# A change to a kernel

A Trainium2 kernel in raw Bass. Each change is traced through the code before it is run; then its result is given, and at the end why.

## The inputs

The reference program's inputs, by name, type and shape:

~~~text
L0_attn_x: float32 [2, 1024, 128]
L0_attn_miu_x: float32 [1, 1, 128]
L0_attn_lambda_: float32 [5, 1, 1, 128]
L0_attn_A_lora: float32 [128, 160]
L0_attn_B_lora: float32 [5, 32, 128]
L0_attn_td_miu: float32 [1, 1, 128]
L0_attn_td_A: float32 [128, 64]
L0_attn_td_B: float32 [64, 128]
L0_attn_u: float32 [2, 64]
L0_attn_Wr: float32 [128, 128]
L0_attn_Wk: float32 [128, 128]
L0_attn_Wv: float32 [128, 128]
L0_attn_Wg: float32 [128, 128]
L0_attn_Wo: float32 [128, 128]
L0_attn_gn_gamma: float32 [128]
L0_attn_gn_beta: float32 [128]
L0_ffn_router_w: float32 [128, 16]
L0_ffn_w1: float32 [16, 128, 256]
L0_ffn_b1: float32 [16, 256]
L0_ffn_w2: float32 [16, 256, 128]
L0_ffn_b2: float32 [16, 128]
L0_c: float32 [2, 128]
L0_wmod: float32 [128, 768]
L1_attn_Wq: float32 [128, 512]
L1_attn_Wk: float32 [128, 512]
L1_attn_Wv: float32 [128, 512]
L1_attn_Wo: float32 [512, 128]
L1_ffn_gate_w: float32 [8, 128]
L1_ffn_w1: float32 [8, 128, 704]
L1_ffn_w2: float32 [8, 704, 128]
L1_ffn_w3: float32 [8, 128, 704]
L1_c: float32 [2, 128]
L1_wmod: float32 [128, 768]
~~~

## The kernel

This version passes the check below. Parts that the changes do not touch are left out, as marked.

~~~python
from contextlib import ExitStack
import numpy as np
import concourse.bass as bass
from concourse import mybir
F32 = mybir.dt.float32
I32 = mybir.dt.int32
U32 = mybir.dt.uint32
ALU = mybir.AluOpType
ACT = mybir.ActivationFunctionType
AX = mybir.AxisListType
P = 128
BATCH, SEQ, C = 2, 1024, 128
CHUNKS = SEQ // P
TILES = BATCH * CHUNKS
LN_EPS = 1e-5
RW_HEADS, RW_DIM = 2, 64
LORA = 32
MIXES = 5
TD_RANK = 64
LEAF = 32
# ... lines 21 to 27 left out
HL_HEADS, HL_DIM = 16, 32
GROUPS = HL_HEADS * HL_DIM // P
HPG = P // HL_DIM
GAMMA = 0.99
E1, E1_LIVE, F1 = 8, 4, 704
# ... lines 33 to 35 left out
ROUTED1 = CHUNKS - 1
# ... lines 37 to 40 left out
PAY = C + 4
MAIN1 = FULL1 * P
EXPERT1 = 2 * F1 + (FULL1 + 1) * C
def shape_constants():
# ... lines 45 to 63 left out
    parts["pair"] = 2 * (row + SEQ * np.repeat(np.arange(BATCH), 2) - P) + np.tile(np.arange(2), BATCH)
# ... lines 65 to 74 left out
CONST_AT, _ = shape_constants()
CONST_COLS = max(b for _, b in CONST_AT.values())
def bass_adaln_stack(nc, t, out):
    ctx = ExitStack()
    with ctx:
        def sb(name, shape, dt=F32):
            return ctx.enter_context(nc.sbuf_tensor(name, shape, dt))
        def sem(name):
            return ctx.enter_context(nc.semaphore(name))
        const = sb("const", [P, CONST_COLS])
        def cst(name):
            a, b = CONST_AT[name]
            return const[:, a:b]
        x_sb = sb("x_sb", [P, TILES, C])
        x_bc = x_sb[:, :, :].rearrange("p (b c) n -> p b c n", b=BATCH)
        eps_pow = sb("eps_pow", [P, 16])
        mod_col = sb("mod_col", [P, 2, 4, BATCH])
        mod_row = sb("mod_row", [P, 2, 2, BATCH, C])
        sbw = sb("sbw", [P, 2, 2, BATCH, C])
        quad = ctx.enter_context(nc.psum_tensor("quad", [P, 4, 512], F32))
        bank = [quad[:, i, :] for i in range(4)]
        bank.append(None)
        pair = ctx.enter_context(nc.psum_tensor("pair", [P, 1024], F32))
        bank[4] = ctx.enter_context(nc.psum_tensor("bank6", [P, 512], F32))
        bank.append(ctx.enter_context(nc.psum_tensor("bank7", [P, 512], F32)))
        W1 = {n: sb(f"hla_w{n}", [P, HL_HEADS * HL_DIM]) for n in "qkv"}
        W1["o"] = sb("hla_wo", [P, GROUPS, C])
        s_w1 = sem("s_w1")
        blank = sb("blank", [P, 2, PAY])
        s_fill = sem("s_fill1")
        t["moe1_slots"] = nc.dram_tensor("moe1_slots", (SLOTS1, PAY), F32, kind="Internal").ap()
        t["moe1_out"] = nc.dram_tensor("moe1_out", (2 * BATCH * SEQ + T1, C), F32, kind="Internal").ap()
        t["moe1_w"] = nc.dram_tensor("moe1_w", (E1_LIVE, P, EXPERT1), F32, kind="Internal").ap()
        t["moe0_slots"] = nc.dram_tensor("moe0_slots", (SLOTS, PAY0), F32, kind="Internal").ap()
        t["moe0_out"] = nc.dram_tensor("moe0_out", (BATCH * SEQ + P, C), F32, kind="Internal").ap()
        s_w2 = sem("s_w2")
        s_w0 = sem("s_w0")
        mv0 = sb("mv0", [P, TILES, 2])
        rstd0 = sb("rstd0", [P, TILES])
        h_pay = sb("h_pay", [P, TILES, PAY0])
# ... lines 115 to 135 stand in the diff
        "miu": ([P, 1], t["miu_col"]),
        "td_miu": ([P, 1], t["td_miu_col"]),
# ... lines 138 to 147 left out
def setup_phase(nc, t, const, x_sb, eps_pow, mod_col, mod_row, sbw, bank, cst, W0T, s_w0, mv, rstd,
                blank):
    with ExitStack() as ctx:
        def sb(name, shape, dt=F32):
            return ctx.enter_context(nc.sbuf_tensor(name, shape, dt))
        def sem(name):
            return nc.alloc_semaphore(name)
# ... lines 155 to 175 left out
        def _(sp):
# ... lines 177 to 187 left out
        def _(pool):
# ... lines 189 to 198 left out
        def _(act):
# ... lines 200 to 202 left out
        def _(dve):
# ... lines 204 to 220 left out
            for layer in range(2):
                dve.wait_ge(s_rows, layer + 1)
                rows = bank[1 + layer][:, :].rearrange("p (g b n) -> p g b n", g=2, b=BATCH)
# ... lines 224 to 235 left out
            for layer in range(2):
                srows = bank[3 + layer][:, :].rearrange("p (k b n) -> p k b n", k=2, b=BATCH)
                dve.tensor_scalar(sbw[:, layer, 0], srows[:, 0], 0.0, None, ALU.add).then_inc(s_clamp, 1)
                dve.tensor_scalar(sbw[:, layer, 1], srows[:, 1], 1.0, None, ALU.add).then_inc(s_clamp, 1)
# ... lines 240 to 242 left out
        def _(pe):
# ... lines 244 to 251 left out
            for layer in range(2):
                for g, part in enumerate((2, 5)):
                    for b in range(BATCH):
                        at = (g * 2 + b) * C
                        pe.matmul(bank[1 + layer][:, at:at + C], silu_c[:, layer, b:b + 1].to_broadcast([P, P]),
                                  wmod[:, layer, part * C:(part + 1) * C], start=True, stop=True)
                for k, part in enumerate((3, 4)):
                    for b in range(BATCH):
                        at = (k * 2 + b) * C
                        last = pe.matmul(bank[3 + layer][:, at:at + C], silu_c[:, layer, b:b + 1].to_broadcast([P, P]),
# ... lines 262 to 268 stand in the diff
        def sem(name):
            return nc.alloc_semaphore(name)
# ... lines 271 to 314 left out
        s_scaled = sem("s_scaled")
# ... lines 316 to 342 left out
        s_gate = sem("s_gate")
# ... lines 344 to 350 left out
        s_nst, s_nrstd, s_nmod = sem("s_nst"), sem("s_nrstd"), sem("s_nmod")
# ... lines 352 to 354 left out
        def halves(a, m):
# ... lines 356 to 360 left out
            return bank[(1, 2, 3, 0, 0)[f]][:, at:at + N]
# ... lines 362 to 367 stand in the diff
            staged = t["moe1_w"].rearrange("e p n -> p e n")
            w1, w3 = t["moe_w1"].rearrange("e p n -> p e n"), t["moe_w3"].rearrange("e p n -> p e n")
            sp.dma_start(staged[:, :, 0:F1], w3).then_inc(s_w2, 16)
            sp.dma_start(staged[:, :, F1:F1 + TAIL1], w1[:, :, MAIN1:F1]).then_inc(s_w2, 16)
            sp.dma_start(staged[:, :, F1 + TAIL1:2 * F1], w1[:, :, 0:MAIN1]).then_inc(s_w2, 16)
            for e in range(E1_LIVE):
                sp.dma_start(t["moe1_w"][e, :, 2 * F1:2 * F1 + MAIN1].rearrange("p (f n) -> p f n", f=FULL1),
                             t["moe_w2"][e, 0:MAIN1, :].rearrange("(f p) n -> p f n", p=P)).then_inc(s_w2, 16)
            sp.dma_start(staged[0:TAIL1, :, 2 * F1 + MAIN1:],
                         t["moe_w2"][:, MAIN1:F1, :].rearrange("e p n -> p e n")).then_inc(s_w2, 16)
            sp.dma_start(staged[TAIL1:P, :, 2 * F1 + MAIN1:],
                         blank[TAIL1:P, 0:1, 0:C].to_broadcast([P - TAIL1, E1_LIVE, C])).then_inc(s_w2, 16)
            slots = t["moe1_slots"].rearrange("(q k p) n -> k p q n", k=2, p=P)
            for k in range(2):
                sp.dma_start(slots[k], blank[:, k:k + 1, :].to_broadcast([P, SLOTS1 // T1, PAY])).then_inc(s_fill, 16)
# ... lines 383 to 397 left out
        def _(dve):
# ... lines 399 to 419 left out
            def gate(n):
# ... lines 421 to 464 left out
            def step(i, q, prepare, tail):
# ... lines 466 to 505 left out
                for k in range(4):
                    rows = slice(k * LEAF, (k + 1) * LEAF)
# ... lines 508 to 519 left out
        def _(pool):
# ... lines 521 to 579 left out
        def _(act):
            act.wait_ge(s_w0, LOADS)
            def modulate(n):
                act.wait_ge(s_xt, n + 1)
                act.wait_ge(s_xn, n * 3 + 1)
                for b in range(BATCH):
                    act.activation(hT[:, b, 1:], bank[1][:, b * P:(b + 1) * P], ACT.Identity,
                                   bias=mod_col[:, 0, 0, b:b + 1], scale=mod_col[:, 0, 1, b:b + 1]).then_inc(s_ht, 1)
            def lora_tanh(n):
                act.wait_ge(s_lora, n + 1)
                act.activation(lh[:, :], bank[1][:, 0:N], ACT.Tanh).then_inc(s_lh, 1)
                rows = slice(3 * LORA, 4 * LORA)
# ... lines 592 to 615 left out
            def scale_heads(n, q):
                act.wait_ge(s_zt, n + 1)
                act.activation(zT[:, :, :], bank[4][:, N:2 * N].rearrange("p (b n) -> p b n", b=BATCH), ACT.Identity,
                               bias=beta[:, 0:1], scale=gamma[:, 0:1]).then_inc(s_z, 1)
# ... lines 620 to 652 left out
        def _(pe):
# ... lines 654 to 664 left out
            def mix(n):
# ... lines 666 to 668 left out
                for f in range(4):
                    rows = slice(f * LORA, (f + 1) * LORA)
                    pe.matmul(mixed(f), b_pad[rows, f, :], lh[rows, :], start=True, stop=True,
                              tile_position=(f * LORA, 0))
                rows = slice(3 * LORA, 4 * LORA)
# ... lines 674 to 700 left out
            def leaf_scores(slot, k_op, r_op):
                for u in range(4):
                    h, b = u // 2, u % 2
                    rows = slice(h * RW_DIM, (h + 1) * RW_DIM)
# ... lines 705 to 722 left out
            def step(i, q, prepare, tail):
# ... lines 724 to 754 left out
                for b in range(BATCH):
                    for k in (0, 2):
                        s0 = b * P + k * LEAF
                        for h in range(RW_HEADS):
                            rows, at = slice(h * RW_DIM, (h + 1) * RW_DIM), (h * BATCH + b) * 256
# ... lines 760 to 762 left out
                for b in range(BATCH):
                    for h in range(RW_HEADS):
                        rows, at = slice(h * RW_DIM, (h + 1) * RW_DIM), (h * BATCH + b) * 256
# ... lines 766 to 795 left out
            def drain(n, q):
                keep_busy(9, 2)
                transpose_heads(n, q)
                keep_busy(3, 2)
# ... lines 800 to 806 stand in the diff
        def sem(name):
            return nc.alloc_semaphore(name)
        GROUP = 4
        NG = TILES // GROUP
        DEPTH = len(bank)
        HALF = DEPTH // 2
# ... lines 813 to 827 stand in the diff
        place = sb("r_place", [P, E0, TILES])
# ... lines 829 to 837 left out
        weights = [sb(f"e_w{k}", [P, W0]) for k in range(DEPTH)]
        xg = [sb(f"e_xg{s}", [P, HALF, PAY0]) for s in range(2)]
        token_of = [sb(f"e_token{s}", [P, HALF], U32) for s in range(2)]
# ... lines 841 to 847 stand in the diff
                                              sem("r_s_step"))
        s_exp, s_slot, s_tile, s_sent = sem("r_s_exp"), sem("r_s_slot"), sem("r_s_tile"), sem("r_s_sent")
        s_x = [sem(f"e_s_x{s}") for s in range(2)]
        s_wt = [sem(f"e_s_wt{k}") for k in range(DEPTH)]
# ... lines 852 to 861 stand in the diff
        def down(k):
            return bank[k][:, 3 * P:4 * P]
        @block.sync
        def _(sp):
            sp.wait_ge(s_zero, 3)
            slots = t["moe0_slots"].rearrange("(q p a) n -> q p (a n)", p=P, a=8)
            for q in range(FILLS):
                sp.dma_start(slots[q], zero[:, :, :].rearrange("p a n -> p (a n)")).then_inc(s_fill, 16)
            def experts_of(i):
                return [sp.value_load(expert[0:1, bass.ds(i * DEPTH + k, 1)], min_val=0, max_val=E0 - 1)
                        for k in range(DEPTH)]
# ... lines 873 to 884 left out
            for i in range(0, ROUNDS - 1):
                experts = experts_of(i + 1)
                for s in range(2):
                    sp.wait_ge(e_xt, i * DEPTH + (s + 1) * HALF)
                    sp.wait_ge(e_tok, i * 2 + s + 1)
                    load_x(s, i + 1)
                    for k in range(s * HALF, (s + 1) * HALF):
                        sp.wait_ge(e_y, i * DEPTH + (k + 1 + DEPTH))
# ... lines 893 to 901 stand in the diff
            pool.tensor_copy(h_pay[:, :, C], cst("token0")).then_inc(s_zero, 1)
            pool.wait_ge(s_zero, 1)
            pool.tensor_copy(zero[:, :, C], cst("spare").to_broadcast([P, 8])).then_inc(s_zero, 1)
            pool.wait_ge(s_zero, 3)
            pool.wait_ge(s_fill, 16 * FILLS)
            pool.wait_ge(s_slot, 1)
            for c in range(TILES):
                pool.indirect_dma_start(out=t["moe0_slots"], out_offset=bass.IndirectOffsetOnAxis(
                    ap=slot[:, c:c + 1], axis=0), in_=h_pay[:, c, :], in_offset=None).then_inc(s_sent, 16)
# ... lines 911 to 917 left out
            for i in range(ROUNDS):
                for s in range(2):
                    pool.wait_ge(e_tok, i * 2 + s + 1)
                    for k in range(HALF):
                        pool.wait_ge(e_y, i * DEPTH + s * HALF + k + 1 + DEPTH)
                        pool.indirect_dma_start(out=t["moe0_out"], out_offset=bass.IndirectOffsetOnAxis(
                            ap=token_of[s][:, k:k + 1], axis=0), in_=yg[s][:, k, :], in_offset=None)\
# ... lines 925 to 942 stand in the diff
                for k in range(DEPTH):
                    act.wait_ge(e_up, i * DEPTH + (k + 1))
# ... lines 945 to 956 stand in the diff
            dve.tensor_copy(lg[:, :, :], bank[4][:, 0:TILES * E0].rearrange("p (c n) -> p c n", c=TILES))\
# ... lines 958 to 967 left out
            dve.tensor_tensor(oh[:, :, :], cst("iota16")[:, :, None].to_broadcast([P, E0, TILES]),
                              idf[:, None, :].to_broadcast([P, E0, TILES]), ALU.is_equal).then_inc(s_oh, 1)
# ... lines 970 to 974 left out
            dve.tensor_tensor(excl[:, :, :], incl[:, :, :], oh[:, :, :], ALU.subtract).then_inc(s_oh, 1)
# ... lines 976 to 1006 left out
            dve.tensor_scalar(weight[:, :], weight[:, :], 1.0, None, ALU.add).then_inc(s_exp, 1)
            dve.wait_ge(s_exp, 2)
            dve.reciprocal(weight[:, :], weight[:, :]).then_inc(s_exp, 1)
            dve.wait_ge(s_exp, 3)
            for i in range(0, ROUNDS):
                def inputs(half):
                    for k in half:
                        dve.wait_ge(e_xt, i * DEPTH + (k + 1))
                        dve.tensor_copy(xgT[k][:, :], tr(k)).then_inc(e_xc, 1)
                def results(half):
                    for k in half:
                        dve.wait_ge(e_down, i * DEPTH + (k + 1))
                        if i:
                            dve.wait_ge(s_out[k // HALF], i * 16 * HALF)
                        dve.tensor_copy(yg[k // HALF][:, k % HALF, :], down(k)).then_inc(e_y, 1)
                first, second = range(HALF), range(HALF, DEPTH)
                inputs(first)
# ... lines 1024 to 1050 stand in the diff
            pe.wait_ge(s_router, 16)
            def logits(g):
                pe.wait_ge(s_ht, g + 1)
                for k in range(GROUP):
                    c = g * GROUP + k
                    last = pe.matmul(bank[4][:, c * E0:(c + 1) * E0], hT[g][:, k, :], router[:, :], start=True,
                                     stop=True)
                return last
            for g in range(NG):
                for k in range(GROUP):
                    last = pe.transpose(bank[g][:, k * P:(k + 1) * P], h_all[:, g * GROUP + k, :], cst("ident"))
                last.then_inc(s_xt, 1)
# ... lines 1063 to 1068 stand in the diff
                      stop=False)
# ... lines 1070 to 1075 stand in the diff
                        pe.wait_ge(s_x[k // HALF], i * 16 + 16)
                        pe.wait_ge(e_y, i * DEPTH + (k + 1))
                        pe.transpose(tr(k), xg[k // HALF][:, k % HALF, 0:C], cst("ident")).then_inc(e_xt, 1)
                def ups(half):
                    for k in half:
                        pe.wait_ge(e_xc, i * DEPTH + (k + 1))
# ... lines 1082 to 1086 left out
                def downs(half):
                    for k in half:
                        pe.wait_ge(e_gelu, i * (2 * DEPTH) + (2 * k + 2))
# ... lines 1090 to 1092 left out
                        pe.matmul(down(k), weights[k][:, W0 - 1:W0].to_broadcast([P, P]), cst("ident"), start=False,
                                  stop=True)\
                            .then_inc(e_down, 1)
                first, second = range(HALF), range(HALF, DEPTH)
                transposes(first)
                ups(first)
                transposes(second)
# ... lines 1100 to 1111 stand in the diff
        def sem(name):
            return nc.alloc_semaphore(name)
        PER = BATCH * GROUPS
        UNITS = CHUNKS * PER
# ... lines 1116 to 1130 left out
        proj, token, left, right = pair[:, 0:512], pair[:, 512:1024], bank[4], bank[5]
        s_zero, s_hT, s_proj, s_qkv = sem("h_s_zero"), sem("h_s_hT"), sem("h_s_proj"), sem("h_s_qkv")
        s_tok, s_kqt, s_ng, s_outc = sem("h_s_tok"), sem("h_s_kqt"), sem("h_s_ng"), sem("h_s_outc")
        s_row, s_mask, s_left, s_gc, s_oc = (sem("h_s_row"), sem("h_s_mask"), sem("h_s_left"), sem("h_s_gc"),
                                             sem("h_s_oc"))
# ... lines 1136 to 1143 stand in the diff
        hn = sb("g_hn", [P, BATCH, C])
        pays = [sb(f"g_pay{q}", [P, BATCH, 2, PAY]) for q in range(2)]
        gprod = sb("g_prod", [P, BATCH, E, C])
# ... lines 1147 to 1150 left out
        oh = sb("g_oh", [P, BATCH, 2, E])
        ohs = sb("g_ohs", [P, BATCH, E])
        cum = sb("g_cum", [P, BATCH, E])
# ... lines 1154 to 1159 left out
        cnt_i = sb("g_cnt_i", [1, E], I32)
        ntile = sb("g_ntile", [1, E])
        ends = sb("g_ends", [1, E])
        le = sb("g_le", [1, TILES1, E])
        ln = sb("g_ln", [1, TILES1, E])
        te = sb("g_te", [1, TILES1])
        bt = sb("g_bt", [1, TILES1])
# ... lines 1167 to 1173 stand in the diff
        r_mx, r_idx, r_idf, r_oh, r_ohs, r_cum = (sem("r1_mx"), sem("r1_idx"), sem("r1_idf"), sem("r1_oh"),
# ... lines 1175 to 1179 left out
        NT, NB = ALL1, 3
# ... lines 1181 to 1187 left out
        token_of = [sb(f"f_token{k}", [P, 2], U32) for k in range(2)]
# ... lines 1189 to 1195 stand in the diff
        f_x = [sem(f"f_s_x{k}") for k in range(NB)]
# ... lines 1197 to 1200 left out
        f_back = [sem(f"f_s_back{b}") for b in range(BATCH)]
        f_sum, f_last, f_out = sem("f_s_sum"), sem("f_s_last"), sem("f_s_out")
        block = ctx.enter_context(nc.Block())
        hT_bc = hT_all[:, :, :].rearrange("p (b c) n -> p b c n", b=BATCH)
        def unit(i, k, d):
            return i + (k + d) // PER, (k + d) % PER
        def live(i, k, d, last=UNITS):
# ... lines 1208 to 1223 left out
        def routed(i, k, at):
# ... lines 1225 to 1227 left out
            return m if 0 <= m < ROUTED1 else None
        def head(h):
            return slice(h * D, (h + 1) * D)
        def block_of(n, f):
            return n * len(F) + f
        def up_bank(n, f):
# ... lines 1234 to 1249 stand in the diff
            pe.sem_inc(s_ng, 3)
# ... lines 1251 to 1254 left out
            def project(i, k):
# ... lines 1256 to 1258 left out
                cols = slice(j * P, (j + 1) * P)
# ... lines 1260 to 1265 stand in the diff
                          stop=True).then_inc(s_proj, 1)
# ... lines 1267 to 1398 left out
            def turn(n):
# ... lines 1400 to 1404 left out
                for k in range(2):
                    rows = xg[n % NB][:, k, 0:C] if n < TILES1 else pays[(CHUNKS - 1) % 2][:, k, 0, 0:C]
# ... lines 1407 to 1446 left out
                up(n, 5)
# ... lines 1448 to 1457 stand in the diff
                    q = unit(i, k, 2)[1]
                    act.wait_ge(s_proj, now + 3)
                    act.activation(qk[q][:, :, :], proj[:, 0:2 * P].rearrange("p (k n) -> p k n", k=2),
# ... lines 1461 to 1466 stand in the diff
                    act.activation(kqt[q][:, :, :], token[:, 0:2 * P].rearrange("p (k n) -> p k n", k=2), ACT.Copy,
                                   scale=GAMMA ** P).then_inc(s_kqt, 1)
                    act.activation(kg[q][:, 0, :], token[:, 0:P], ACT.Copy,
                                   scale=cst("decay_inv")[:, 0:1]).then_inc(s_kqt, 1)
                if live(i, k, -1):
                    q = unit(i, k, -1)[1]
                    act.wait_ge(s_tok, filled(i, k))
                    act.activation(kg[q][:, 1, :], token[:, 2 * P:3 * P], ACT.Copy, scale=-1.0).then_inc(s_ng, 1)
                if k % GROUPS == 2 and live(i, k, -3):
# ... lines 1476 to 1479 left out
                    act.activation(added[b][:, :], token[:, 3 * P:4 * P], ACT.Copy,
                                   scale=cst("decay_out")[:, 0:1]).then_inc(s_outc, 1)
                if live(i, k, 0):
                    act.wait_ge(s_left, now + 1)
                    act.activation(gT[k][:, :], left[:, 0:P], ACT.Copy).then_inc(s_gc, 1)
                if live(i, k, -2):
                    q = unit(i, k, -2)[1]
                    act.wait_ge(s_left, now + 1)
                    act.activation(oT[q][:, :], left[:, P:2 * P], ACT.Copy).then_inc(s_oc, 1)
# ... lines 1489 to 1509 left out
            for n in range(NT):
# ... lines 1511 to 1514 left out
                if n == LATE:
                    weigh(CHUNKS - 1)
        @block.vector
        def _(dve):
            for k in range(PER):
                dve.memset(states[k][:, :], 0.0).then_inc(s_zero, 1)
            dve.memset(lg[:, :, :], -3.0e38).then_inc(s_zero, 1)
# ... lines 1522 to 1527 stand in the diff
                    dve.bn_stats(nst[:, b, :], x_bc[:, b, bass.ds(m, 1), :]).then_inc(r_st, 1)
                dve.wait_ge(r_st, m * 4 + 2)
                dve.nop(nofuse=True)
                for b in range(BATCH):
                    dve.bn_aggr(nmv[:, b, :], nst[:, b, :]).then_inc(r_st, 1)
            def normalise(m):
                dve.wait_ge(r_st, m * 4 + 4)
                for b in range(BATCH):
                    dve.scalar_tensor_tensor(out=hn[:, b, None, :], in0=x_bc[:, b, bass.ds(m, 1), :],
                                             scalar=nmv[:, b, 0:1], in1=sbw[:, 1, b:b + 1, :], op0=ALU.subtract,
                                             op1=ALU.mult).then_inc(r_mod, 1)
                dve.wait_ge(r_mod, m * 2 + 2)
                dve.wait_ge(r_rstd, m * 2 + 2)
                if m >= 2:
                    dve.wait_ge(r_sent[m % 2], m // 2 * 64)
                for b in range(BATCH):
                    dve.scalar_tensor_tensor(out=pays[m % 2][:, b, 0, 0:C], in0=hn[:, b, :], scalar=nrstd[:, b:b + 1],
                                             in1=sbw[:, 0, b, :], op0=ALU.mult, op1=ALU.add).then_inc(r_h, 1)
            def logits(m):
                dve.wait_ge(r_gl, m * 2 + 2)
                for b in range(BATCH):
                    dve.tensor_reduce(lg[:, b, 0:E], gprod[:, b, :, :], AX.X, ALU.add).then_inc(r_lg, 1)
# ... lines 1550 to 1593 left out
            def step(i, k):
# ... lines 1595 to 1609 left out
                for at, part in ((3, stats), (4, normalise), (5, logits), (6, top2)):
                    m = routed(i, k, at)
                    if m is not None:
                        part(m)
                a = 0 if live(i, k, 1) else 2
                z = 3 if live(i, k, -1) else 2
                if live(i, k, 1) or live(i, k, -1):
                    dve.wait_ge(s_row, now + 2)
# ... lines 1618 to 1623 stand in the diff
                dve.wait_ge(s_cnt, 1)
                dve.tensor_scalar(cnt_i[:, :], proj[0:1, 3 * P:3 * P + E], float(T1 - 1), None, ALU.add).then_inc(s_tab, 1)
# ... lines 1626 to 1630 left out
                dve.scalar_tensor_tensor(out=ntile[:, :], in0=cst("iota16")[0:1, 0:E], scalar=-float(CAP1 // T1),
# ... lines 1632 to 1636 left out
                dve.tensor_tensor(le[:, :, :], ends[:, None, :].to_broadcast([1, TILES1, E]),
                                  cst("iota_tile")[0:1, :, None].to_broadcast([1, TILES1, E]), ALU.is_le).then_inc(s_tab, 1)
# ... lines 1639 to 1644 left out
                dve.tensor_scalar(expert_of[:, :], te[:, :], float(E - 1), None, ALU.min).then_inc(s_tab, 1)
# ... lines 1646 to 1707 left out
            for b in range(BATCH):
                dve.wait_ge(f_y, (NT - 1) * 2 + b + 1)
                dve.tensor_tensor(y_last[:, b, :], y_last[:, b, :], mod_row[:, 1, 1, b, :], ALU.mult).then_inc(f_last, 1)
            for b in range(BATCH):
                dve.wait_ge(f_last, b + 1)
                dve.tensor_tensor(x_sb[:, b * CHUNKS + z, :], x_sb[:, b * CHUNKS + z, :], y_last[:, b, :], ALU.add)\
# ... lines 1714 to 1720 stand in the diff
                n = i * BATCH + (b + 1)
                pool.wait_ge(s_outc, n)
                pool.tensor_tensor(added[b][:, :], added[b][:, :], mod_row[:, 1, 0, b, :], ALU.mult)\
                    .then_inc(s_gated, 1)
                pool.wait_ge(s_gated, n)
                pool.tensor_tensor(x_bc[:, b, bass.ds(i, 1), :], x_bc[:, b, bass.ds(i, 1), :], added[b][:, None, :],
                                   ALU.add).then_inc(s_x, 1)
            def deviation(m):
                pool.wait_ge(r_st, m * 4 + 4)
                pool.nop(nofuse=True)
                pool.tensor_scalar(nrstd[:, :], nmv[:, :, 1], LN_EPS, None, ALU.add).then_inc(r_rstd, 1)
                pool.wait_ge(r_rstd, m * 2 + 1)
                pool.tensor_tensor(nrstd[:, :], nrstd[:, :], eps_pow[:, 0:BATCH], ALU.pow).then_inc(r_rstd, 1)
            def products(m):
                for b in range(BATCH):
                    pool.wait_ge(r_h, m * BATCH + (b + 1))
                    pool.tensor_tensor(gprod[:, b, :, :], gate_rows[:, :, :],
                                       pays[m % 2][:, b, 0:1, 0:C].to_broadcast([P, E, C]), ALU.mult).then_inc(r_gl, 1)
# ... lines 1739 to 1759 left out
            for q in range(2):
                pool.memset(pays[q][:, :, :, :], 0.0).then_inc(s_gset, 1)
            pool.wait_ge(s_gset, 2)
            for q in range(2):
# ... lines 1764 to 1772 stand in the diff
                    ready(i - 2)
                    send(i - 2, 0, 0)
                    pool.wait_ge(s_proj, i * PER + 4)
                    send(i - 2, 0, 1)
# ... lines 1777 to 1782 stand in the diff
                    deviation(i - 1)
# ... lines 1784 to 1820 left out
            for b in range(BATCH):
                part = slice(b * CHUNKS, b * CHUNKS + ROUTED1)
                pool.wait_ge(f_back[b], 16)
                pool.tensor_tensor(back[b][:, :, 0, :], back[b][:, :, 0, :], back[b][:, :, 1, :], ALU.add)\
                    .then_inc(f_sum, 1)
                pool.wait_ge(f_sum, b * 3 + 1)
                pool.tensor_tensor(back[b][:, :, 0, :], back[b][:, :, 0, :],
                                   mod_row[:, 1, 1, b:b + 1, :].to_broadcast([P, ROUTED1, C]), ALU.mult).then_inc(f_sum, 1)
                pool.wait_ge(f_sum, b * 3 + 2)
# ... lines 1830 to 1836 stand in the diff
                e = (sp.value_load(expert_of[0:1, n:n + 1], min_val=0, max_val=E - 1) if n < TILES1 else n - TILES1)
                if n >= NB:
# ... lines 1839 to 1849 left out
            for q in range(2):
                sp.wait_ge(r_sent[q], (ROUTED1 + 1 - q) // 2 * 64)
# ... lines 1852 to 1864 left out
            rows = out.rearrange("b (c p) n -> b p c n", p=P)
# ... lines 1866 to 1920 left out
~~~

## The check

Each version is built for the chip and then run in the instruction-level simulator with its race detector on. The run must end, and the outputs must be finite and agree with the reference within bounds. A version can fail by a data race, a semaphore race, a deadlock, NaN or inf, wrong values, a read of memory that it has not written, or a refusal by the build. The simulator fills memory that was never written with NaN and refuses most reads of bytes that still belong to an earlier tile.

## Change 1, to the kernel above

~~~diff
--- before.py
+++ after.py
@@ -115,21 +115,27 @@
         h_all = h_pay[:, :, 0:C]
         router = sb("router", [P, E0])
         s_router = sem("s_router")
+        gate = sb("g_gate", [P, E1_LIVE])
+        gate_rows = sb("g_gate_rows", [P, E1_LIVE, C])
+        s_gate = sem("s_gate1")
+        yt = sb("e_yt", [P, TILES, C])
+        weight = sb("router_weight", [P, TILES])
+        s_back = [sem(f"s_back{g}") for g in range(1 + BATCH)]
         W0T = {n: sb(n, shape) for n, (shape, _) in rwkv_parameters(t).items()}
         with nc.cleanup_on_exit():
             setup_phase(nc, t, const, x_sb, eps_pow, mod_col, mod_row, sbw, bank, cst, W0T, s_w0, mv0, rstd0,
                         blank)
         with nc.cleanup_on_exit():
             rwkv_phase(nc, t, const, x_bc, eps_pow, mod_col, mod_row, bank, pair, cst, W0T, s_w0, mv0, rstd0, W1, s_w1,
-                       s_w2, sbw[:, 0], h_all, blank, s_fill, router, s_router)
+                       s_w2, sbw[:, 0], h_all, blank, s_fill, router, s_router, gate, s_gate)
         halves = [pair[:, 0:512], pair[:, 512:1024]]
         with nc.sbuf_tensor("hT_all", [P, TILES, P], F32) as hT_all:
             with nc.cleanup_on_exit():
-                expert_phase(nc, t, x_sb, h_pay, h_all, eps_pow, mod_row, mod_col, bank + halves, cst, hT_all, router,
-                             s_router)
+                expert_phase(nc, t, const, h_pay, bank + halves, cst, router, s_router, gate, gate_rows, s_gate, yt,
+                             weight, s_back)
             with nc.cleanup_on_exit():
-                layer1_phase(nc, t, x_sb, x_bc, eps_pow, sbw[:, 1], mod_row, quad, bank, pair, cst, hT_all, W1, s_w1,
-                             s_w2, s_fill, out)
+                layer1_phase(nc, t, const, x_sb, x_bc, eps_pow, sbw[:, 1], mod_col, mod_row, quad, bank, pair, cst,
+                             hT_all, W1, s_w1, s_w2, s_fill, gate_rows, yt, weight, s_back, out)
 def rwkv_parameters(t):
     return {
         "lamb": ([P, MIXES], t["lambda_cols"]),
@@ -262,7 +268,7 @@
                                          wmod[:, layer, part * C:(part + 1) * C], start=True, stop=True)
                 last.then_inc(s_rows, 1)
 def rwkv_phase(nc, t, const, x_bc, eps_pow, mod_col, mod_row, bank, pair, cst, W0T, s_w0, mv, rstd, W1, s_w1, s_w2, sbw,
-               h_all, blank, s_fill, router, s_router):
+               h_all, blank, s_fill, router, s_router, gate, s_gate):
     with ExitStack() as ctx:
         def sb(name, shape, dt=F32):
             return ctx.enter_context(nc.sbuf_tensor(name, shape, dt))
@@ -362,6 +368,7 @@
         @block.sync
         def _(sp):
             sp.dma_start(router[:, :], t["L0_ffn_router_w"]).then_inc(s_router, 16)
+            sp.dma_start(gate[:, :], t["gate_cols"]).then_inc(s_gate, 16)
             for n in "qkv":
                 sp.dma_start(W1[n][:, :], t["L1_attn_W" + n]).then_inc(s_w1, 16)
             sp.dma_start(W1["o"][:, :, :], t["L1_attn_Wo"].rearrange("(j p) n -> p j n", p=P)).then_inc(s_w1, 16)
@@ -800,7 +807,7 @@
                 output(n, q)
                 keep_busy(8, 2)
             steps(pe, front, step, (drain,))
-def expert_phase(nc, t, x_sb, h_pay, h_all, eps_pow, mod_row, mod_col, bank, cst, hT_all, router, s_router):
+def expert_phase(nc, t, const, h_pay, bank, cst, router, s_router, gate, gate_rows, s_gate, yt, weight, s_back):
     with ExitStack() as ctx:
         def sb(name, shape, dt=F32):
             return ctx.enter_context(nc.sbuf_tensor(name, shape, dt))
@@ -813,15 +820,12 @@
         ROUNDS = SLOT_TILES // DEPTH
         FILLS = SLOTS // (P * 8)
         zero = sb("zero", [P, 8, PAY0])
-        st = sb("r_st", [P, TILES, 6])
-        mv = sb("r_mv", [P, TILES, 2])
-        rstd = sb("r_rstd", [P, TILES])
+        h_all = h_pay[:, :, 0:C]
         hT = [sb(f"r_hT{g}", [P, GROUP, P]) for g in range(NG)]
         lg = sb("r_lg", [P, TILES, E0])
         mx = sb("r_mx", [P, TILES, 8])
         idx = sb("r_idx", [P, TILES, 8], U32)
         idf = sb("r_idf", [P, TILES])
-        weight = sb("router_weight", [P, TILES])
         oh = sb("r_oh", [P, E0, TILES])
         incl = sb("r_incl", [P, E0, TILES])
         excl = sb("r_excl", [P, E0, TILES])
@@ -841,7 +845,6 @@
         xgT = [sb(f"e_xgT{k}", [P, P]) for k in range(DEPTH)]
         hid = [sb(f"e_hid{k}", [P, 2, P]) for k in range(DEPTH)]
         yg = [sb(f"e_yg{s}", [P, HALF, C]) for s in range(2)]
-        yt = sb("e_yt", [P, TILES, C])
         s_zero, s_fill = sem("r_zero"), sem("r_fill")
         s_xt, s_ht, s_logit, s_lg, s_mx = sem("r_s_xt"), sem("r_s_ht"), sem("r_s_logit"), sem("r_s_lg"), sem("r_s_mx")
         s_idx, s_oh, s_rank, s_cnt, s_step = (sem("r_s_idx"), sem("r_s_oh"), sem("r_s_rank"), sem("r_s_cnt"),
@@ -852,10 +855,8 @@
         s_out = [sem(f"e_s_out{s}") for s in range(2)]
         e_xt, e_xc, e_up, e_gelu, e_down, e_y = (sem("e_s_xt"), sem("e_s_xc"), sem("e_s_up"), sem("e_s_gelu"),
                                                  sem("e_s_down"), sem("e_s_y"))
-        s_back = [sem(f"e_s_back{g}") for g in range(NG)]
         e_tok = sem("e_s_tok")
-        s_scaled, s_added, s_nst = sem("e_s_scaled"), sem("e_s_added"), sem("e_s_nst")
-        s_nrstd, s_nxn, s_nxt, s_nht = sem("e_s_nrstd"), sem("e_s_nxn"), sem("e_s_nxt"), sem("e_s_nht")
+        s_grow, s_growc = sem("e_s_grow"), sem("e_s_growc")
         block = ctx.enter_context(nc.Block())
         def tr(k):
             return bank[k][:, 2 * P:3 * P]
@@ -893,9 +894,11 @@
                         load_weights(k, experts[k])
             for s in range(2):
                 sp.wait_ge(s_out[s], 16 * HALF * ROUNDS)
-            for g in range(NG):
-                sp.dma_start(yt[:, g * GROUP:(g + 1) * GROUP, :], t["moe0_out"][g * GROUP * P:(g + 1) * GROUP * P, :]
-                             .rearrange("(k p) n -> p k n", p=P)).then_inc(s_back[g], 16)
+            rows = t["moe0_out"][0:BATCH * SEQ, :].rearrange("(b c p) n -> p b c n", b=BATCH, p=P)
+            back = yt[:, :, :].rearrange("p (b c) n -> p b c n", b=BATCH)
+            sp.dma_start(back[:, :, 0, :], rows[:, :, 0, :]).then_inc(s_back[0], 16)
+            for b in range(BATCH):
+                sp.dma_start(back[:, b, 1:, :], rows[:, b, 1:, :]).then_inc(s_back[1 + b], 16)
         @block.gpsimd
         def _(pool):
             pool.memset(zero[:, :, :], 0.0).then_inc(s_zero, 1)
@@ -925,18 +928,15 @@
                             .then_inc(s_out[s], 16)
                         if k == HALF - 2 and (s == 0 or i + 1 < ROUNDS):
                             tokens(i + s, 1 - s)
-            for g in range(NG):
-                part = slice(g * GROUP, (g + 1) * GROUP)
-                pool.wait_ge(s_nst, (g + 1) * 2 * GROUP)
-                pool.tensor_scalar(rstd[:, part], mv[:, part, 1], LN_EPS, None, ALU.add).then_inc(s_nrstd, 1)
-                pool.wait_ge(s_nrstd, 2 * g + 1)
-                pool.tensor_tensor(rstd[:, part], rstd[:, part], eps_pow[:, 0:GROUP], ALU.pow).then_inc(s_nrstd, 1)
         @block.scalar
         def _(act):
             for g in range(NG):
                 act.wait_ge(s_xt, g + 1)
                 act.activation(hT[g][:, :, :], bank[g][:, :].rearrange("p (k n) -> p k n", k=GROUP),
                                ACT.Copy).then_inc(s_ht, 1)
+            act.wait_ge(s_grow, 1)
+            act.activation(gate_rows[:, :, :], bank[6][:, 0:E1_LIVE * C].rearrange("p (e n) -> p e n", e=E1_LIVE),
+                           ACT.Copy).then_inc(s_growc, 1)
             act.wait_ge(s_mx, TILES)
             act.activation(weight[:, :], mx[:, :, 0], ACT.Exp, scale=-1.0).then_inc(s_exp, 1)
             for i in range(0, ROUNDS):
@@ -945,12 +945,6 @@
                     for f in range(2):
                         act.activation(hid[k][:, f, :], bank[k][:, f * P:(f + 1) * P], ACT.Gelu,
                                        bias=weights[k][:, 2 * F0 + f:2 * F0 + f + 1]).then_inc(e_gelu, 1)
-            for g in range(NG):
-                b = g * GROUP // CHUNKS
-                act.wait_ge(s_nxt, g + 1)
-                act.activation(hT_all[:, g * GROUP:(g + 1) * GROUP, :],
-                               bank[g][:, :].rearrange("p (k n) -> p k n", k=GROUP), ACT.Identity,
-                               bias=mod_col[:, 1, 0, b:b + 1], scale=mod_col[:, 1, 1, b:b + 1]).then_inc(s_nht, 1)
         @block.vector
         def _(dve):
             dve.wait_ge(s_logit, 1)
@@ -1024,27 +1018,6 @@
                 inputs(second)
                 results(first)
                 results(second)
-            for g in range(NG):
-                tiles = range(g * GROUP, (g + 1) * GROUP)
-                dve.wait_ge(s_back[g], 16)
-                for c in tiles:
-                    dve.scalar_tensor_tensor(out=yt[:, c, :], in0=yt[:, c, :], scalar=weight[:, c:c + 1],
-                                             in1=mod_row[:, 0, 1, c // CHUNKS, :], op0=ALU.mult,
-                                             op1=ALU.mult).then_inc(s_scaled, 1)
-                dve.wait_ge(s_scaled, (g + 1) * GROUP)
-                part = slice(g * GROUP, (g + 1) * GROUP)
-                dve.tensor_tensor(x_sb[:, part, :], x_sb[:, part, :], yt[:, part, :], ALU.add).then_inc(s_added, 1)
-                dve.wait_ge(s_added, g + 1)
-                for c in tiles:
-                    dve.bn_stats(st[:, c, :], x_sb[:, c, :]).then_inc(s_nst, 1)
-                dve.wait_ge(s_nst, g * 2 * GROUP + GROUP)
-                for c in tiles:
-                    dve.bn_aggr(mv[:, c, :], st[:, c, :]).then_inc(s_nst, 1)
-            for g in range(NG):
-                dve.wait_ge(s_nrstd, 2 * g + 2)
-                for c in range(g * GROUP, (g + 1) * GROUP):
-                    dve.tensor_scalar(h_all[:, c, :], x_sb[:, c, :], mv[:, c, 0:1], rstd[:, c:c + 1], ALU.subtract,
-                                      ALU.mult).then_inc(s_nxn, 1)
         @block.tensor
         def _(pe):
             pe.sem_inc(e_y, DEPTH)
@@ -1063,6 +1036,11 @@
                 if g:
                     logits(g - 1)
             logits(NG - 1).then_inc(s_logit, 1)
+            pe.wait_ge(s_gate, 16)
+            for e in range(E1_LIVE):
+                last = pe.matmul(bank[6][:, e * C:(e + 1) * C], gate[:, e:e + 1].to_broadcast([P, P]), cst("ident"),
+                                 start=True, stop=True)
+            last.then_inc(s_grow, 1)
             pe.wait_ge(s_oh, 2)
             pe.matmul(bank[0][:, 0:E0], cst("ones"), incl[:, :, TILES - 1], start=True, stop=True).then_inc(s_cnt, 1)
             pe.matmul(bank[5][:, 0:E0 * TILES], cst("before"), oh[:, :, :].rearrange("p e c -> p (e c)"), start=True,
@@ -1070,6 +1048,7 @@
             pe.wait_ge(s_oh, 3)
             pe.matmul(bank[5][:, 0:E0 * TILES], cst("ones"), excl[:, :, :].rearrange("p e c -> p (e c)"), start=False,
                       stop=True).then_inc(s_rank, 1)
+            pe.wait_ge(s_growc, 1)
             for i in range(0, ROUNDS):
                 def transposes(half):
                     for k in half:
@@ -1100,12 +1079,11 @@
                 downs(first)
                 ups(second)
                 downs(second)
-            for g in range(NG):
-                pe.wait_ge(s_nxn, (g + 1) * GROUP)
-                for k in range(GROUP):
-                    last = pe.transpose(bank[g][:, k * P:(k + 1) * P], h_all[:, g * GROUP + k, :], cst("ident"))
-                last.then_inc(s_nxt, 1)
-def layer1_phase(nc, t, x_sb, x_bc, eps_pow, sbw, mod_row, quad, bank, pair, cst, hT_all, W, s_w1, s_w2, s_fill, out):
+            pe.wait_ge(e_y, ROUNDS * DEPTH + 1)
+            for _ in range(14):
+                pe.matmul(bank[0][:, 0:2 * P], cst("ident"), const[:, 0:2 * P], start=True, stop=True)
+def layer1_phase(nc, t, const, x_sb, x_bc, eps_pow, sbw, mod_col, mod_row, quad, bank, pair, cst, hT_all, W, s_w1, s_w2,
+                 s_fill, gate_rows, yt, weight, s_back, out):
     with ExitStack() as ctx:
         def sb(name, shape, dt=F32):
             return ctx.enter_context(nc.sbuf_tensor(name, shape, dt))
@@ -1136,8 +1114,6 @@
         s_right, s_ac, s_st = sem("h_s_right"), sem("h_s_ac"), sem("h_s_st")
         s_gated, s_x = sem("h_s_gated"), sem("h_s_x")
         E = E1_LIVE
-        gate = sb("g_gate", [P, E])
-        gate_rows = sb("g_gate_rows", [P, E, C])
         nst = sb("g_st", [P, BATCH, 6])
         nmv = sb("g_mv", [P, BATCH, 2])
         nrstd = sb("g_rstd", [P, BATCH])
@@ -1167,7 +1143,14 @@
         rt = sb("g_rt", [1, TILES1])
         expert_of = sb("g_expert_of", [1, TILES1], I32)
         row_of = sb("g_row_of", [1, TILES1], I32)
-        s_gate, s_grow, s_growc, s_gset = sem("g_s_gate"), sem("g_s_grow"), sem("g_s_growc"), sem("g_s_gset")
+        s_gset = sem("g_s_gset")
+        yt_bc = yt[:, :, :].rearrange("p (b c) n -> p b c n", b=BATCH)
+        pst = sb("p_st", [P, BATCH, 6])
+        pmv = sb("p_mv", [P, BATCH, 2])
+        prstd = sb("p_rstd", [P, BATCH])
+        pxn = sb("p_xn", [P, BATCH, C])
+        p_scaled, p_added, p_st, p_rstd = sem("p_s_scaled"), sem("p_s_added"), sem("p_s_st"), sem("p_s_rstd")
+        p_xn, p_turn, p_hT = sem("p_s_xn"), sem("p_s_turn"), sem("p_s_hT")
         s_acc = sem("g_s_acc")
         r_st, r_rstd, r_mod, r_h, r_gl, r_lg = (sem("r1_st"), sem("r1_rstd"), sem("r1_mod"), sem("r1_h"), sem("r1_gl"),
                                                 sem("r1_lg"))
@@ -1189,7 +1172,7 @@
         yg = [sb(f"f_y{k}", [P, 2, C]) for k in range(2)]
         y_last = sb("f_y_last", [P, BATCH, C])
         cw = sb("f_cw", [P, BATCH, E])
-        back = [sb(f"f_back{b}", [P, ROUTED1, 2, C]) for b in range(BATCH)]
+        back = [yt[:, 0:ROUTED1 * 2, :].rearrange("p (c k) n -> p c k n", k=2), sb("f_back1", [P, ROUTED1, 2, C])]
         warm = sb("f_warm", [P, 1])
         turned = pair[:, 512:512 + T1]
         acc = [bank[4][:, 0:P], bank[5][:, 0:P]]
@@ -1234,16 +1217,22 @@
             return quad[:, block_of(n, f) % 4, :]
         def x_of(n):
             return xT[n % 2] if n < TILES1 else xT_last
+        def entering(c, b):
+            return bank[b][:, 0:P] if c == 0 else proj[:, 3 * P:4 * P]
+        def enters(i, k):
+            return (i + 1, k - 3) if k in (3, 4) and 0 <= i < CHUNKS - 1 else None
         COUNT = (CHUNKS - 1, PER + 1)
         LATE = 3
         @block.tensor
         def _(pe):
-            pe.wait_ge(s_gate, 16)
-            for e in range(E):
-                last = pe.matmul(left[:, e * C:(e + 1) * C], gate[:, e:e + 1].to_broadcast([P, P]), cst("ident"),
-                                 start=True, stop=True)
-            last.then_inc(s_grow, 1)
-            pe.wait_ge(s_growc, 1)
+            def enter(c, b):
+                pe.wait_ge(p_xn, c * BATCH + b + 1)
+                pe.transpose(entering(c, b), pxn[:, b, :], cst("ident")).then_inc(p_turn, 1)
+            for _ in range(9):
+                pe.matmul(bank[2][:, 0:2 * P], cst("ident"), const[:, 0:2 * P], start=True, stop=True)
+            for b in range(BATCH):
+                enter(0, b)
+            pe.wait_ge(p_hT, BATCH)
             pe.wait_ge(s_w1, 16 * 4)
             pe.sem_inc(s_qkv, 2)
             pe.sem_inc(s_kqt, 2)
@@ -1260,6 +1249,10 @@
                 if j == 0:
                     pe.wait_ge(s_hT, m * BATCH + (b + 1))
                 pe.wait_ge(s_qkv, (now + 3) * 2)
+                if 0 <= i < CHUNKS - 1 and k in (4, 5):
+                    pe.wait_ge(p_hT, (i + 1) * BATCH + k - 3)
+                if enters(i, k):
+                    enter(*enters(i, k))
                 pe.matmul(proj[:, 0:P], W["q"][:, cols], hT[b][:, :], start=True, stop=True)
                 pe.matmul(proj[:, P:2 * P], W["k"][:, cols], hT[b][:, :], start=True, stop=True)
                 pe.matmul(proj[:, 2 * P:3 * P], hT[b][:, :], W["v"][:, cols], start=True,
@@ -1448,10 +1441,13 @@
             down(NT - 1)
         @block.scalar
         def _(act):
-            act.wait_ge(s_grow, 1)
-            act.activation(gate_rows[:, :, :], left[:, 0:E * C].rearrange("p (e n) -> p e n", e=E), ACT.Copy)\
-                .then_inc(s_growc, 1)
             act.sem_inc(s_x, BATCH)
+            def enter(c, b):
+                act.wait_ge(p_turn, c * BATCH + b + 1)
+                act.activation(hT_all[:, b * CHUNKS + c, :], entering(c, b), ACT.Identity, bias=mod_col[:, 1, 0, b:b + 1],
+                               scale=mod_col[:, 1, 1, b:b + 1]).then_inc(p_hT, 1)
+            for b in range(BATCH):
+                enter(0, b)
             def step(i, k):
                 now = i * PER + k
                 if live(i, k, 2):
@@ -1461,6 +1457,8 @@
                                    ACT.Copy).then_inc(s_qkv, 1)
                     act.activation(vt[q][:, :], proj[:, 2 * P:3 * P], ACT.Copy,
                                    scale=cst("decay_inv")[:, 0:1]).then_inc(s_qkv, 1)
+                    if enters(i, k):
+                        enter(*enters(i, k))
                 if live(i, k, 1):
                     q = unit(i, k, 1)[1]
                     act.wait_ge(s_tok, filled(i, k))
@@ -1522,6 +1520,30 @@
             dve.tensor_copy(cum[:, 0, :], cst("base4")).then_inc(s_zero, 1)
             dve.wait_ge(s_zero, PER + 2)
             dve.sem_inc(s_st, PER)
+            def join(c):
+                for g in (range(1) if c == 0 else range(1, 1 + BATCH)):
+                    dve.wait_ge(s_back[g], 16)
+                for b in range(BATCH):
+                    dve.scalar_tensor_tensor(out=yt_bc[:, b, c, :], in0=yt_bc[:, b, c, :],
+                                             scalar=weight[:, b * CHUNKS + c:b * CHUNKS + c + 1],
+                                             in1=mod_row[:, 0, 1, b, :], op0=ALU.mult, op1=ALU.mult).then_inc(p_scaled, 1)
+                dve.wait_ge(p_scaled, c * BATCH + BATCH)
+                dve.tensor_tensor(x_bc[:, :, c, :], x_bc[:, :, c, :], yt_bc[:, :, c, :], ALU.add).then_inc(p_added, 1)
+                dve.wait_ge(p_added, c + 1)
+                for b in range(BATCH):
+                    dve.bn_stats(pst[:, b, :], x_bc[:, b, c, :]).then_inc(p_st, 1)
+                dve.wait_ge(p_st, c * 4 + 2)
+                for b in range(BATCH):
+                    dve.bn_aggr(pmv[:, b, :], pst[:, b, :]).then_inc(p_st, 1)
+            def centred(c):
+                dve.wait_ge(p_rstd, c * 2 + 2)
+                if c:
+                    dve.wait_ge(p_turn, c * BATCH)
+                for b in range(BATCH):
+                    dve.tensor_scalar(pxn[:, b, :], x_bc[:, b, c, :], pmv[:, b, 0:1], prstd[:, b:b + 1], ALU.subtract,
+                                      ALU.mult).then_inc(p_xn, 1)
+            join(0)
+            centred(0)
             def stats(m):
                 dve.wait_ge(s_x, m * BATCH + 2 * BATCH)
                 for b in range(BATCH):
@@ -1618,6 +1640,10 @@
                     dve.tensor_tensor(masked[k % 4][:, :, a * P:z * P], quad[:, :, a * P:z * P],
                                       cst("causal")[:, None, a * P:z * P].to_broadcast([P, HPG, (z - a) * P]),
                                       ALU.mult).then_inc(s_mask, 1)
+                if 0 <= i < CHUNKS - 1 and k == 1:
+                    join(i + 1)
+                if 0 <= i < CHUNKS - 1 and k == 2:
+                    centred(i + 1)
                 if (i, k) == (CHUNKS - 1, PER):
                     table()
             def table():
@@ -1714,7 +1740,13 @@
                     .then_inc(f_last, 1)
         @block.gpsimd
         def _(pool):
+            def spread(c):
+                pool.wait_ge(p_st, c * 4 + 4)
+                pool.tensor_scalar(prstd[:, :], pmv[:, :, 1], LN_EPS, None, ALU.add).then_inc(p_rstd, 1)
+                pool.wait_ge(p_rstd, c * 2 + 1)
+                pool.tensor_tensor(prstd[:, :], prstd[:, :], eps_pow[:, 0:BATCH], ALU.pow).then_inc(p_rstd, 1)
             def fetch(i, b):
+                pool.wait_ge(p_hT, i * BATCH + b + 1)
                 pool.tensor_tensor(hT[b][:, None, :], hT_bc[:, b, bass.ds(i, 1), :], cst("ones")[:, None, :],
                                    ALU.mult).then_inc(s_hT, 1)
             def add(i, b):
@@ -1764,9 +1796,9 @@
                 pool.tensor_scalar(pays[q][:, :, :, C], cst("pair").rearrange("p (b k) -> p b k", b=BATCH),
                                    float(2 * P * (q - 1)), None, ALU.add).then_inc(s_gset, 1)
             pool.wait_ge(s_gset, 4)
+            spread(0)
             for b in range(BATCH):
                 fetch(0, b)
-            pool.wait_ge(s_growc, 1)
             pool.wait_ge(s_fill, 32)
             def chunk(i, first=2, last=False):
                 if first >= 2:
@@ -1777,6 +1809,7 @@
                 if first >= 1:
                     add(i - 1, 1)
                 if not last:
+                    spread(i + 1)
                     pool.wait_ge(s_proj, i * PER + GROUPS)
                     fetch(i + 1, 0)
                 if first >= 1:
@@ -1830,7 +1863,6 @@
                 pool.tensor_tensor(x_sb[:, part, :], x_sb[:, part, :], back[b][:, :, 0, :], ALU.add).then_inc(f_sum, 1)
         @block.sync
         def _(sp):
-            sp.dma_start(gate[:, :], t["gate_cols"]).then_inc(s_gate, 16)
             sp.wait_ge(s_w2, 16 * (5 + E1_LIVE))
             sp.wait_ge(s_table, 1)
             def weights(n):
~~~

### Trace

1. Hunks in order.
 - Top level: hoists `gate`, `gate_rows`, `s_gate = sem("s_gate1")`, `yt`, `weight`, `s_back` (3 semaphores); the three phase calls gain or lose arguments.
 - `rwkv_phase` signature gains `gate, s_gate`. Its `sp` body gains a DMA of `gate_cols` incrementing `s_gate` by 16.
 - `expert_phase`: drops the st/mv/rstd buffers, defines `h_all` locally, adds `s_grow, s_growc`, reloads `yt` with 3 DMAs, and removes the tail (scale, add, norm, transpose into `hT_all`). Gate rows go through bank[6]; 14 filler matmuls go to bank[0].
 - `layer1_phase`: adds the p_* buffers and semaphores, `entering`, `enters`, `join`, `centred`, `spread`. `back[0]` becomes a view of `yt`. The gate DMA and the gate matmuls are removed.

2. Bank numbering in the expert phase. `bank + halves` has 6 + 2 = 8 entries, so bank[6] is `pair[:, 0:512]`. E1_LIVE*C = 4*128 = 512 columns, one full bank. PE fills four blocks and the last increments `s_grow`; ACT waits `s_grow` 1, reads, and increments `s_growc`. PE does `pe.wait_ge(s_growc, 1)` before the rounds first write `tr(6)`. Closed by that wait.

3. Who writes `gate` before that matmul, and does `pe.wait_ge(s_gate, 16)` see it? In `expert_phase`, `s_gate` is the parameter, i.e. the top-level semaphore "s_gate1". The only printed line meant to raise it is in `rwkv_phase`: `sp.dma_start(gate[:, :], t["gate_cols"]).then_inc(s_gate, 16)`. The old increment in layer1's `sp` is removed.

4. Which object is `s_gate` inside `rwkv_phase`? The parameter list ends `router, s_router, gate, s_gate`. The body, at the 8-space level shared with `s_scaled` and `s_nst`, has `s_gate = sem("s_gate")`, with `sem` returning `nc.alloc_semaphore(name)`. That line lies between the `rwkv_phase` header and its `@block.sync`, with no other function header printed between, so it rebinds the parameter. The `sp` closure looks the name up in the enclosing function after the rebinding. So the DMA increments rwkv's own "s_gate", and "s_gate1" is not raised by this line.

5. Is `gate` shadowed too? `def gate(n)` stands inside the `_(dve)` body of rwkv, so it is local to that body. The `sp` body still sees the buffer, and the data lands in `g_gate`. Only the semaphore is wrong.

6. Consequence in the expert phase: "s_gate1" stays 0, and PE stops at `pe.wait_ge(s_gate, 16)`. `s_grow` is never raised, ACT stops at `act.wait_ge(s_grow, 1)` before the Exp, DVE never gets `s_exp`, and no slot or round follows. If execution reaches it, this hang holds on every schedule.

7. Consequence earlier, in rwkv. Its own `s_gate` existed in the passing code, beside `def gate(n)`, as a handshake counter. The lines that wait on it and increment it are left out, so their exact values cannot be set down. What the print shows: the DMA is second on SP's queue with no wait before it, so +16 arrives in steps early in the phase. The Trainium skill's DMA page says each participating SDMA engine posts its own +1, and on HWDGE the sequencer writes the remaining 16 − k at once. For a [128, 4] load k is 16, so sixteen separate +1 writes arrive. An engine-side wait for `s_gate` >= 1, 2, ... can then be met by these writes before the gate work it guards. Nothing orders the DMA against those waits. Unless this counter is unused, a wait can be met by different increments, and the guarded read would follow early.

8. Remaining places: `entering` in layer1. For c > 0 the transpose writes `proj[:, 3P:4P]`, in the bank holding q, k and v. PE waits `s_qkv` (now + 3)*2 first. ACT's `enter` read of proj comes after its `s_qkv` increments, so that count alone would not cover it. At the following steps PE also has `pe.wait_ge(p_hT, (i + 1) * BATCH + k - 3)` for k in (4, 5). With i = 0: k = 4 asks 3, raised by entering (1, 0); k = 5 asks 4, raised by (1, 1). For i = 6: 15 and 16. The read is covered.

9. `pxn` reuse: `centred(c)` waits `p_turn` c*2, i.e. both transposes of c−1. For c = 1 that is 2 and for c = 7 it is 14; the totals agree. `prstd` and `pmv`: pool's `spread(c)` waits `p_st` c*4 + 4. DVE's rewrite of `pmv` in `join(c+1)` comes after `centred(c)`, which waited `p_rstd` c*2 + 2, so pool's read is over.

10. `fetch(i, b)` waits `p_hT` i*2 + b + 1. Pool's `spread(i + 1)` depends on `join(i + 1)` at DVE step k = 1, and `fetch(i + 1, 0)` on the ACT entry at k = 3, ahead of unit (i+1, 0), which PE projects at k = 6. No cycle is visible in the printed lines.

11. Filler matmuls in the expert tail: `e_y` totals DEPTH + ROUNDS*DEPTH. The wait ROUNDS*DEPTH + 1 means the last round's first result is copied, so `down(0)` in bank[0] has been read. `back[0]` over `yt` needs the joins finished before the gather; the gather's waits are left out.

12. Forecast. The deciding fault is the rebinding in step 4. Met first is rwkv's own counter taking 16 stray DMA increments, which should be reported as a wait that different increments can meet. It precedes the PE hang on "s_gate1" in the following phase. The hang is the alternative if the race detector lets rwkv's waits through; a data race on the guarded buffer is a third form.

Verdict before the run: it fails with a semaphore race (chance of passing: 4 in 100).

### Result

The version failed with a semaphore race.

~~~text
SemaphoreRace: PE (I-2091) waits for semaphore $146 s_gate >= 1, which can be met by SP (I-212) (incremented it to 16) and also by DVE (I-278) (incremented it to 17): on hardware the wait may pass after either.
~~~

## Trying a fix

Step 4 found it. $146 is rwkv's own `s_gate`: SP (I-212) is likely the `gate_cols` load, raising it to 16; DVE (I-278) makes it 17, and either can meet the wait of PE (I-2091) for 1. The load needs the top-level semaphore under an unshadowed name.

~~~diff
--- before.py
+++ after.py
@@ -269,5 +269,5 @@
                 last.then_inc(s_rows, 1)
 def rwkv_phase(nc, t, const, x_bc, eps_pow, mod_col, mod_row, bank, pair, cst, W0T, s_w0, mv, rstd, W1, s_w1, s_w2, sbw,
-               h_all, blank, s_fill, router, s_router, gate, s_gate):
+               h_all, blank, s_fill, router, s_router, gate, s_gate1):
     with ExitStack() as ctx:
         def sb(name, shape, dt=F32):
@@ -369,5 +369,5 @@
         def _(sp):
             sp.dma_start(router[:, :], t["L0_ffn_router_w"]).then_inc(s_router, 16)
-            sp.dma_start(gate[:, :], t["gate_cols"]).then_inc(s_gate, 16)
+            sp.dma_start(gate[:, :], t["gate_cols"]).then_inc(s_gate1, 16)
             for n in "qkv":
                 sp.dma_start(W1[n][:, :], t["L1_attn_W" + n]).then_inc(s_w1, 16)
~~~

The positional call now binds the top-level semaphore to `s_gate1`, so rwkv's own counter loses the stray 16 and `pe.wait_ge(s_gate, 16)` in `expert_phase` is met. No count, buffer or instruction is added. The risk is a second fault, hidden so far, in the expert gate rows or in layer 1's `join`, `enter` and `back[0]` over `yt`. The printed waits appear to close these, but the gather's waits are left out. Chance of passing: 80 in 100.

The patched version passed the check.

The pass confirms the renaming: the check finds no race on rwkv's counter and the expert phase goes past its gate wait. It does not bear separately on the left-out gather waits that the forecast mentions, and the patched version was not run on a chip. The patch cures the fault, adds no order and gives up nothing of the change. The printed lines show no other place with this slip.

## Why change 1 failed

The rule that decides the case comes from the check's own treatment of waits for at least a count. An increment that the wait did not count but that can meet it in place of a counted one is safe only when it is ordered after the wait or after the increments that the wait counted. The gate load on SP is ordered after neither.

A chip would be harmed. The PE wait could pass before the DVE work that it presumably guards. In addition, no printed line of the failing version raises "s_gate1", so the expert phase would hang there (not run).

In the passing kernel no gate DMA touched rwkv's counter: layer 1's `sp` loaded `gate` with a semaphore of its own.

The trace in hindsight. The forecast was right. Step 4 decided it by seeing the rebinding, and step 7 drew the consequence. The message supplies what step 7 could not see, a PE wait for 1 and a DVE increment on the same counter; step 7 had to lean on left-out lines for its waits.

One wording in step 4 is false: "no other function header printed between". `def sb`, `def sem` and `def halves` are printed between; they are nested, so the rebinding stands.

The second fault, PE stuck on "s_gate1" (step 6), was not reached by the failing run. The patched version does not have it, since its DMA raises "s_gate1". The counts in steps 8, 9 and 11 recount correctly.

To carry over. When a change passes a semaphore into a long function as a parameter, search that function's body for an assignment to the same name: a local rebinding sends the increment to another counter and starves the wait in the other phase.
